# A change to a kernel

A Trainium2 kernel in Tile. Each change is traced through the code before it is run; then its result is given, and at the end why.

## The inputs

From the reference program:

~~~python
kernel_name = 'mk_adaln_d1_jaxref_r4_b07c2d'
_drawn_inputs = setup_inputs
def setup_inputs(seed: int=0):
    np.random.seed(seed)
    _w = jnp.asarray
    def _L0_attn_setup():
        import jax, jax.numpy as jnp
        import numpy as np
        B, P, D = (8, 256, 256)
        H, N = (16, 64)
        key = jax.random.key(seed)
        k1, k2, k3 = jax.random.split(key, 3)
        inputs = jax.random.normal(k1, (B, P, D), dtype=jnp.float32)
        w_qkv = jax.random.normal(k2, (H, 3, D, N), dtype=jnp.float32) * 0.05
        w_o = jax.random.normal(k3, (N * H, D), dtype=jnp.float32) * 0.05
        return {'inputs': inputs, 'w_qkv': w_qkv, 'w_o': w_o}
    _L0_attn_in = _L0_attn_setup()
    def _L0_ffn_setup():
        import jax, jax.numpy as jnp
        import numpy as np
        B, S, HID, DFF, E, K = (4, 512, 256, 1024, 8, 512)
        key = jax.random.key(seed)
        ks = jax.random.split(key, 4)
        sc_h = 1.0 / np.sqrt(HID)
        sc_f = 1.0 / np.sqrt(DFF)
        return {'x': jax.random.normal(ks[0], (B, S, HID), jnp.float32), 'router_w': jax.random.normal(ks[1], (HID, E), jnp.float32) * sc_h, 'router_b': jnp.zeros((E,), jnp.float32), 'w1': jax.random.normal(ks[2], (E, HID, DFF), jnp.float32) * sc_h, 'b1': jnp.zeros((E, DFF), jnp.float32), 'w2': jax.random.normal(ks[3], (E, DFF, HID), jnp.float32) * sc_f, 'b2': jnp.zeros((E, HID), jnp.float32)}
    _L0_ffn_in = _L0_ffn_setup()
    _L0_c = _w((lambda *s: np.random.randn(*s).astype(np.float32) * 0.05)(8, 256))
    _L0_wmod = _w((lambda *s: np.random.randn(*s).astype(np.float32) * 0.05)(256, 6 * 256) * 256 ** (-0.5))
    _d = {'L0_attn_inputs': _L0_attn_in['inputs'], 'L0_attn_w_qkv': _L0_attn_in['w_qkv'], 'L0_attn_w_o': _L0_attn_in['w_o'], 'L0_ffn_router_w': _L0_ffn_in['router_w'], 'L0_ffn_router_b': _L0_ffn_in['router_b'], 'L0_ffn_w1': _L0_ffn_in['w1'], 'L0_ffn_b1': _L0_ffn_in['b1'], 'L0_ffn_w2': _L0_ffn_in['w2'], 'L0_ffn_b2': _L0_ffn_in['b2'], 'L0_c': _L0_c, 'L0_wmod': _L0_wmod}
    _x0 = _d['L0_attn_inputs']
    _d['L0_attn_inputs'] = jax.random.normal(jax.random.fold_in(jax.random.key(seed), 1), (8, 1024, 256), dtype=_x0.dtype)
    del _x0
    return _d
def setup_inputs(seed=0):
    import zlib
    import numpy as np
    out = dict(_drawn_inputs(seed))
    spreads = {'L0_ffn_router_b': (0.0, 2.0), 'L0_ffn_b1': (0.0, 2.0), 'L0_ffn_b2': (0.0, 2.0)}
    factors = {'L0_attn_w_qkv': 3.036, 'L0_attn_w_o': 3.014}
    for name, (base, spread) in spreads.items():
        noise = np.random.default_rng([zlib.crc32(name.encode()), seed]).standard_normal(out[name].shape)
        drawn = base * np.exp(spread * noise) if base else spread * noise
        out[name] = jnp.asarray(drawn.astype(out[name].dtype))
    for name, factor in factors.items():
        out[name] = (out[name] * factor).astype(out[name].dtype)
    return out
~~~

## The kernel

This version passes the check below.

~~~python
from contextlib import ExitStack
import concourse.bass as bass
import concourse.tile as tile
from concourse import mybir
from concourse._compat import with_exitstack
from concourse.masks import make_identity, make_upper_triangular
F32 = mybir.dt.float32
BF16 = mybir.dt.bfloat16
I32 = mybir.dt.int32
AF = mybir.ActivationFunctionType
ALU = mybir.AluOpType
AX = mybir.AxisListType
PSUM = bass.MemoryType.PSUM
DRAM = bass.MemoryType.DRAM
P = 128
EPS = 1e-5
@with_exitstack
def adaln_block(
    ctx: ExitStack,
    tc: tile.TileContext,
    x: bass.AP,
    w_qkv: bass.AP,
    w_o: bass.AP,
    router_w: bass.AP,
    router_b: bass.AP,
    w1: bass.AP,
    b1: bass.AP,
    w2: bass.AP,
    b2: bass.AP,
    c: bass.AP,
    wmod: bass.AP,
    out: bass.AP,
):
    nc = tc.nc
    B, S, D = x.shape
    H, _, _, N = w_qkv.shape
    E, _, F = w1.shape
    K = 512
    KC = D // P
    NT = S // P
    NTT = B * NT
    NP = H // 2
    QB = 512
    FC = F // P
    KT = K // P
    ROW = D + E
    WIDE = ROW + D
    scale = 1.0 / N**0.5
    const = ctx.enter_context(tc.tile_pool(name="const", bufs=1))
    dram = ctx.enter_context(tc.tile_pool(name="dram", bufs=1, space=DRAM))
    ident = const.tile([P, P], F32, name="ident")
    make_identity(nc, ident)
    ones = const.tile([P, P], F32, name="ones")
    nc.gpsimd.memset(ones, 1.0)
    mhalf = const.tile([P, 1], F32, name="mhalf")
    nc.gpsimd.memset(mhalf, -0.5)
    rw = const.tile([P, KC, E], F32, name="rw")
    rb = const.tile([P, E], F32, name="rb")
    ident_b = const.tile([P, P], BF16, name="ident_b")
    nc.vector.tensor_copy(ident_b, ident)
    three = const.tile([P, P], BF16, name="three")
    nc.vector.memset(three, 0.0)
    for j in range(2):
        nc.vector.memset(three[j * N : j * N + 3, :], 1.0)
    b1_sb = const.tile([P, E, FC], F32, name="b1_sb")
    scores = const.tile([P, KT, E, NTT // KT], F32, name="scores")
    modT = const.tile([P, 2 * KC, B], F32, name="modT")
    steps_of = const.tile([P, 16, 4], I32, name="steps_of")
    mod_d = dram.tile([B, 3 * D], F32, name="mod_d")
    gb_d = dram.tile([B, D], F32, name="gb_d")
    rows_d = dram.tile([B * S, WIDE], F32, name="rows_d")
    def rstd_of(pool, mv, n, name):
        ve = pool.tile([P, n], F32, tag="ve", name=f"ve_{name}")
        nc.gpsimd.tensor_scalar(ve, mv[:, :, 1], EPS, 1.0, op0=ALU.add, op1=ALU.mult)
        rs = pool.tile([P, n], F32, tag="rs", name=f"rs_{name}")
        nc.gpsimd.tensor_tensor(rs, ve, mhalf[:, :1].to_broadcast([P, n]), ALU.pow)
        return rs
    def stats_of(pool, src, n, name):
        mv = pool.tile([P, n, nc.vector.BN_AGGR_DIM], F32, tag="mv", name=f"mv_{name}")
        for i in range(n):
            st = pool.tile([P, nc.vector.BN_STATS_DIM], F32, tag="st", name=f"st_{name}_{i}")
            nc.vector.bn_stats(st, src[:, i, :])
            nc.vector.bn_aggr(mv[:, i, :], st)
        return mv
    NSU = B * NP * 2
    PB = 16
    QH = QB // 2
    LAG = 6
    attn = ExitStack()
    wp = attn.enter_context(tc.tile_pool(name="wts", bufs=1))
    work = attn.enter_context(tc.tile_pool(name="work", bufs=2))
    small = attn.enter_context(tc.tile_pool(name="small", bufs=4))
    ps_s = attn.enter_context(tc.tile_pool(name="ps_s", bufs=2, space=PSUM))
    ps_b = attn.enter_context(tc.tile_pool(name="ps_b", bufs=1, space=PSUM))
    ps_av = attn.enter_context(tc.tile_pool(name="ps_av", bufs=1, space=PSUM))
    ps_m = attn.enter_context(tc.tile_pool(name="ps_m", bufs=1, space=PSUM))
    H0 = 4
    wqs = [wp.tile([P, KC, 3, n, N], F32, name=f"wq{i}") for i, n in enumerate((H0, H - H0))]
    wo = wp.tile([P, NP, D], F32, name="wo")
    parts_of = [wp.tile([P, 4, 2, N], BF16, name=f"parts{i}") for i in range(2)]
    def wq_of(k, a, h, n=1):
        i, h0 = (0, h) if h < H0 else (1, h - H0)
        return wqs[i][:, k, a, h0] if n == 1 else wqs[i][:, k, a, h0 : h0 + n, :]
    def wq_load(eng, i, a):
        heads = slice(0, H0) if i == 0 else slice(H0, H)
        for k in range(KC):
            eng.dma_start(
                wqs[i][:, k, a],
                w_qkv[heads, a, k * P : (k + 1) * P, :].rearrange("h p n -> p h n"),
            )
    c_sb = small.tile([B, D], F32, tag="row", name="c_sb", bufs=6)
    nc.scalar.dma_start(c_sb, c)
    wm = [work.tile([P, KC, 2 * D], F32, tag=t, name=f"wm{i}", bufs=n)
          for i, (t, n) in enumerate((("p", PB), ("ot", 2), ("ot", 2)))]
    def wm_load(eng, i):
        eng.dma_start(
            wm[i], wmod[:, 2 * i * D : 2 * (i + 1) * D].rearrange("(k p) m -> p k m", p=P)
        )
    wm_load(nc.scalar, 0)
    x_first = []
    for i in range(2):
        t = work.tile([P, NT // 2, D], F32, tag="p", name=f"x_first{i}", bufs=PB)
        nc.sync.dma_start(
            t, x[0, i * S // 2 : (i + 1) * S // 2, :].rearrange("(t p) d -> p t d", p=P)
        )
        x_first.append(t)
    def late_loads():
        for a in (2, 1, 0):
            wq_load(nc.sync, 1, a)
        for i in (1, 2):
            wm_load(nc.sync, i)
        nc.sync.dma_start(wo, w_o.rearrange("(i p) d -> p i d", p=P))
        nc.sync.dma_start(rw, router_w.rearrange("(k p) e -> p k e", p=P))
        nc.sync.dma_start(rb, router_b.rearrange("(o e) -> o e", o=1).to_broadcast([P, E]))
        nc.sync.dma_start(b1_sb, b1.rearrange("e (f p) -> p e f", p=P))
    sT = small.tile([P, KC, B], F32, tag="dq", name="sT", bufs=2)
    mod_row = []
    def mod_silu():
        pt = ps_m.tile([P, KC, B], F32, tag="mm", name="pt")
        for k in range(KC):
            nc.tensor.transpose(pt[:, k, :], c_sb[:, k * P : (k + 1) * P], ident[:B, :B])
        nc.scalar.activation(sT, pt, AF.Exp, scale=-1.0)
        nc.vector.tensor_scalar_add(sT, sT, 1.0)
        nc.vector.reciprocal(sT, sT)
        nc.vector.tensor_mul(sT, sT, pt)
    def mod_columns():
        pm = ps_av.tile([P, 2 * KC, B], F32, tag="av", name="pm")
        for m in range(2 * KC):
            for k in range(KC):
                nc.tensor.matmul(
                    pm[:, m, :], wm[0][:, k, m * P : (m + 1) * P], sT[:, k, :],
                    start=(k == 0), stop=(k == KC - 1),
                )
        nc.vector.tensor_copy(modT[:, :KC, :], pm[:, :KC, :])
        nc.vector.tensor_scalar_add(modT[:, KC:, :], pm[:, KC:, :], 1.0)
    def mod_rows(i):
        if i == 0:
            mod_row.append(work.tile([B, 4 * D], F32, tag="rb", name="mrow", bufs=1))
        mrow = mod_row[0]
        pr = ps_m.tile([B, 2 * D], F32, tag="mm", name=f"pr{i}")
        for k in range(KC):
            nc.tensor.matmul(
                pr, sT[:, k, :], wm[1 + i][:, k, :], start=(k == 0), stop=(k == KC - 1)
            )
        nc.scalar.copy(mrow[:, 2 * i * D : (2 * i + 2) * D], pr)
        if i == 0:
            return
        nc.vector.tensor_scalar_add(mrow[:, 2 * D : 3 * D], mrow[:, 2 * D : 3 * D], 1.0)
        for i in (0, 3):
            g = mrow[:, i * D : (i + 1) * D]
            sign = small.tile([B, D], F32, tag="ox", name=f"sign{i}", bufs=3)
            nc.vector.tensor_scalar(sign, g, 0.0, 2.0, op0=ALU.is_ge, op1=ALU.mult)
            size = small.tile([B, D], F32, tag="at", name=f"size{i}", bufs=2)
            nc.vector.scalar_tensor_tensor(size, g, -1.0, g, op0=ALU.mult, op1=ALU.max)
            nc.vector.tensor_scalar_max(size, size, 0.25)
            nc.vector.scalar_tensor_tensor(g, sign, -1.0, size, op0=ALU.add, op1=ALU.mult)
        nc.sync.dma_start(mod_d, mrow[:, : 3 * D])
        nc.sync.dma_start(gb_d, mrow[:, 3 * D :])
    hTs, mods, qks, vs, oTs = {}, {}, {}, {}, {}
    tops, turned, rows_of, less, probs, sums, avs = {}, {}, {}, {}, {}, {}, {}
    oT_d = [dram.tile([NP, P, S], F32, name=f"oT_d{b}") for b in range(B)]
    steps = {}
    def at(g, where, f, *args):
        steps.setdefault((g, where), []).append((f, args))
    def run(g, where):
        for f, args in steps.pop((g, where), ()):
            f(*args)
    ln_x = {}
    def bank(shape, name, start=False):
        if start:
            return ps_s.tile(shape, F32, tag="s", name=name)
        return ps_m.tile(shape, F32, tag="mm", name=name)
    def ln_load(b, t):
        ln_x[b, t] = small.tile([P, 2, D], F32, tag="lnx", name=f"lnx{b}_{t}", bufs=2)
        nc.sync.dma_start(
            ln_x[b, t], x[b, 2 * t * P : (2 * t + 2) * P, :].rearrange("(i p) d -> p i d", p=P)
        )
    def ln_stats(b, t):
        ln_x[b, t] = ln_x[b, t], stats_of(small, ln_x[b, t], 2, f"a{b}_{t}")
    def ln_first(t):
        ln_x[0, t] = x_first[t // 2][:, 2 * (t % 2) : 2 * (t % 2) + 2, :]
        ln_stats(0, t)
    def ln_norm(b, t):
        xt, mv = ln_x[b, t]
        rs = rstd_of(small, mv, 2, f"a{b}_{t}")
        for i in range(2):
            eng = nc.vector if b == 0 else nc.gpsimd
            eng.tensor_scalar(
                xt[:, i, :], xt[:, i, :], mv[:, i, 0:1], rs[:, i : i + 1],
                op0=ALU.subtract, op1=ALU.mult,
            )
    def ln_out(b, t):
        if t == 0:
            hTs[b] = work.tile([P, KC, S], F32, tag="hT", name=f"hT{b}")
        xt = ln_x.pop((b, t))[0]
        pt = bank([P, KC, 2 * P], f"ptx{b}_{t}", (b, t) in ((0, 0), (0, 1)))
        if b == 0:
            for k in range(KC):
                for i in range(2):
                    nc.tensor.transpose(
                        pt[:, k, i * P : (i + 1) * P], xt[:, i, k * P : (k + 1) * P], ident
                    )
                nc.scalar.activation(
                    hTs[b][:, k, 2 * t * P : (2 * t + 2) * P], pt[:, k, :], AF.Identity,
                    bias=modT[:, k, b : b + 1], scale=modT[:, KC + k, b : b + 1],
                )
            return
        for k in range(KC):
            for i in range(2):
                for m in range(2):
                    c0 = k * P + m * N
                    nc.tensor.matmul(
                        pt[m * N : (m + 1) * N, k, i * P : (i + 1) * P],
                        xt[:, i, c0 : c0 + N], ident, start=True, stop=True,
                    )
        for k in range(KC):
            nc.vector.tensor_scalar(
                hTs[b][:, k, 2 * t * P : (2 * t + 2) * P], pt[:, k, :],
                modT[:, KC + k, b : b + 1], modT[:, k, b : b + 1],
                op0=ALU.mult, op1=ALU.add,
            )
    def ln_task(b, t, g):
        at(g - 4, "load", ln_load, b, t)
        at(g - 2, "post", ln_stats, b, t)
        at(g - 1, "pool", ln_norm, b, t)
        at(g, "m2", ln_out, b, t)
    def qk_task(b, p, i):
        a, half = (1, i) if i < 2 else (0, i - 2)
        if half == 0:
            qks[b, p, a] = work.tile([P, S], F32, tag="qk"[a], name=f"qk{a}_{b}_{p}")
        pq = bank([P, 512], f"pq{b}_{p}_{i}", (b, p) == (0, 0) and i % 2 == 0)
        sl = slice(half * 512, half * 512 + 512)
        for k in range(KC):
            for m in range(2):
                nc.tensor.matmul(
                    pq[m * N : (m + 1) * N, :], wq_of(k, a, 2 * p + m), hTs[b][:, k, sl],
                    start=(k == 0), stop=(k == KC - 1),
                )
        if a == 0:
            nc.scalar.mul(qks[b, p, a][:, sl], pq, scale)
        else:
            nc.scalar.copy(qks[b, p, a][:, sl], pq)
    def v_task(b, g, t):
        if t == 0:
            vs[b, g] = work.tile([P, NT, 4 * N], F32, tag="v", name=f"v{b}_{g}")
        pv = ps_m.tile([P, 2, 4 * N], F32, tag="mm", name=f"pv{b}_{g}_{t}")
        for i in range(2):
            for k in range(KC):
                for m in range(2):
                    t0 = (2 * t + i) * P + m * N
                    nc.tensor.matmul(
                        pv[m * N : (m + 1) * N, i, :], hTs[b][:, k, t0 : t0 + N],
                        wq_of(k, 2, 4 * g, 4),
                        start=(k == 0), stop=(k == KC - 1),
                    )
        nc.scalar.copy(vs[b, g][:, 2 * t : 2 * t + 2, :], pv)
    def unit(u):
        return u // (2 * NP), u // 2 % NP, u % 2
    def scores_mm(u, c):
        b, p, h = unit(u)
        qt, kt = qks[b, p, 0], qks[b, p, 1]
        ps = ps_s.tile([P, 2, QB], F32, tag="s", name=f"s{u}_{c}")
        for j in range(2):
            r = slice(j * N, (j + 1) * N)
            nc.tensor.matmul(
                ps[:, j, :], kt[r, c * P : (c + 1) * P], qt[r, h * QB : (h + 1) * QB],
                start=True, stop=True,
            )
        return ps
    def scores_out(u, c, ps):
        probs[u, c] = work.tile([P, 2, QB], F32, tag="p", name=f"p{u}_{c}", bufs=PB)
        nc.scalar.copy(probs[u, c], ps)
        if c == 0:
            return
        if c == 1:
            tops[u] = work.tile([P, 2, QB], F32, tag="top", name=f"top{u}", bufs=1)
        nc.vector.tensor_tensor(tops[u], probs[u, 0] if c == 1 else tops[u], ps, ALU.max)
    def max_turn(u):
        top = tops.pop(u)
        turned[u] = ps_s.tile([P, 8, P], F32, tag="s", name=f"tt{u}")
        for j in range(2):
            for t in range(4):
                nc.tensor.transpose(
                    turned[u][:, 4 * j + t, :], top[:, j, t * P : (t + 1) * P], ident
                )
    def split_max(u):
        tt = turned.pop(u)
        nm = tt[:, :2, :8]
        nc.vector.tensor_reduce(nm[:, 0, :], tt, AX.X, ALU.max, negate=True)
        part = [
            parts_of[u % 2][:, :, :, i].rearrange("p t j -> p j t") for i in range(3)
        ]
        whole, rest = (nm[:, i, :].rearrange("p (j t) -> p j t", j=2) for i in range(2))
        nc.vector.tensor_copy(part[0], whole)
        nc.vector.tensor_sub(rest, whole, part[0])
        nc.vector.tensor_copy(part[1], rest)
        nc.vector.tensor_sub(part[2], rest, part[1])
    def max_rows(u):
        pn = ps_m.tile([P, QB], BF16, tag="mm", name=f"pn{u}")
        for t in range(4):
            for j in range(2):
                nc.tensor.transpose(
                    pn[j * N : (j + 1) * N, t * P : (t + 1) * P],
                    parts_of[u % 2][:, t, j, :], ident_b,
                )
        rows_of[u] = work.tile([P, QB], BF16, tag="nr", name=f"nr{u}")
        nc.scalar.copy(rows_of[u], pn)
    def max_spread(u):
        less[u] = ps_b.tile([P, 2, QB], F32, tag="less", name=f"less{u}")
        rows = rows_of.pop(u)
        for j in range(2):
            r = slice(j * N, (j + 1) * N)
            nc.tensor.matmul(less[u][:, j, :], three[r, :], rows[r, :], start=True, stop=True)
    def subtract(u, c):
        nc.vector.tensor_tensor(probs[u, c], probs[u, c], less[u], ALU.add)
    def exp_of(u, c):
        nc.scalar.activation(probs[u, c], probs[u, c], AF.Exp)
    def values_mm(u, c):
        b, p, h = unit(u)
        if c == 0:
            avs[u] = ps_av.tile([P, QB], F32, tag="av", name=f"av{u}")
        v, pT = vs[b, p // 2], probs[u, c]
        for j in range(2):
            hh = 2 * (p % 2) + j
            nc.tensor.matmul(
                avs[u][j * N : (j + 1) * N, :], v[:, c, hh * N : (hh + 1) * N], pT[:, j, :],
                start=(c == 0), stop=(c == NT - 1),
            )
    def values_out(u):
        b, p, h = unit(u)
        if h == 0:
            oTs[b, p] = work.tile([P, S], F32, tag="oT", name=f"oT{b}_{p}", bufs=2)
        nc.scalar.copy(oTs[b, p][:, h * QB : (h + 1) * QB], avs.pop(u))
    def add_up(u, i):
        pts = [probs.pop((u, 2 * i + k)) for k in range(2)]
        if i == 0:
            sums[u] = work.tile([P, 2, QB], F32, tag="acc", name=f"acc{u}")
            nc.gpsimd.tensor_tensor(sums[u], pts[0], pts[1], ALU.add)
        else:
            for pt in pts:
                nc.gpsimd.tensor_tensor(sums[u], sums[u], pt, ALU.add)
    den_d, rden_d = {}, {}
    at_hand = {(B - 1, p): None for p in (NP - 2, NP - 1)}
    def den_out(u):
        pd = ps_m.tile([P, QH], F32, tag="mm", name=f"pd{u}")
        den_mm(pd, sums.pop(u))
        den_store(u, pd)
    def den_mm(pd, src, start=True, stop=True):
        for j in range(2):
            for i in range(2):
                r = (2 * j + i) * 32
                nc.tensor.matmul(
                    pd[r : r + 32, :], ones[:, :32], src[:, j, i * QH : (i + 1) * QH],
                    start=start, stop=stop, tile_position=(0, r),
                )
    def den_store(u, pd):
        b, p, h = unit(u)
        den = small.tile([P, QH], F32, tag="den", name=f"den{u}", bufs=2)
        nc.scalar.copy(den, pd)
        if h == 0:
            den_d[b, p] = dram.tile([2, S], F32, name=f"den_d{b}_{p}")
        nc.sync.dma_start(
            den_d[b, p][:, h * QB : (h + 1) * QB].rearrange("j (i q) -> j i q", i=2),
            den[::32, :],
        )
    dens = {}
    def den_load(b, p):
        dens[b, p] = small.tile([P, 2 * S // P], F32, tag="dq", name=f"dq{b}_{p}", bufs=2)
        nc.sync.dma_start(
            dens[b, p], den_d.pop((b, p)).rearrange("j s -> (j s)").rearrange("(p c) -> p c", p=P)
        )
    def den_inv(b, p):
        nc.vector.reciprocal(dens[b, p], dens[b, p])
        rd = dram.tile([2, S], F32, name=f"rden_d{b}_{p}")
        nc.sync.dma_start(
            rd.rearrange("j s -> (j s)").rearrange("(p c) -> p c", p=P), dens.pop((b, p))
        )
        rden_d[b, p] = rd
    def den_spread(b, p):
        dens[b, p] = work.tile([P, S], F32, tag="rb", name=f"rb{b}_{p}", bufs=1)
        rd = rden_d.pop((b, p))
        for j in range(2):
            nc.sync.dma_start(
                dens[b, p][j * N : (j + 1) * N, :], rd[j : j + 1, :].to_broadcast([N, S])
            )
    def den_mul(b, p):
        oT = oTs.pop((b, p))
        if (b, p) == (B - 1, NP - 1):
            nc.vector.tensor_mul(oT, oT, dens.pop((b, p)))
        else:
            nc.gpsimd.tensor_tensor(oT, oT, dens.pop((b, p)), ALU.mult)
        if (b, p) in at_hand:
            at_hand[b, p] = oT
        else:
            nc.sync.dma_start(oT_d[b][p], oT)
    o_x, o_h, o_t = {}, {}, {}
    def out_load(b, t):
        if t == 0:
            mods[b] = work.tile([P, 3, D], F32, tag="mod", name=f"mod{b}", bufs=1)
            nc.sync.dma_start(
                mods[b].rearrange("p m d -> p (m d)"),
                mod_d[b : b + 1, :].to_broadcast([P, 3 * D]),
            )
        o_x[b, t] = small.tile([P, 1, D], F32, tag="ox", name=f"ox{b}_{t}", bufs=3)
        nc.sync.dma_start(o_x[b, t][:, 0, :], x[b, t * P : (t + 1) * P, :])
        o_t[b, t] = work.tile([P, NP, P], F32, tag="ot", name=f"ot{b}_{t}")
        nc.sync.dma_start(
            o_t[b, t], oT_d[b][:, :, t * P : (t + 1) * P].rearrange("n p s -> p n s")
        )
    def out_proj(pool, b, t):
        n = f"{b}_{t}"
        po = pool.tile([P, D], F32, tag="mm", name=f"po{n}")
        ot = o_t.pop((b, t))
        for p in range(NP):
            for m in range(2):
                nc.tensor.matmul(
                    po[m * N : (m + 1) * N, :], ot[:, p, m * N : (m + 1) * N], wo[:, p, :],
                    start=(p == 0), stop=(p == NP - 1),
                )
        out_add(b, t, po)
    def out_add(b, t, po):
        n = f"{b}_{t}"
        x1 = o_x[b, t]
        tmp = small.tile([P, D], F32, tag="at", name=f"at{n}", bufs=2)
        nc.vector.tensor_mul(tmp, po, mods[b][:, 0, :])
        nc.vector.tensor_add(x1[:, 0, :], x1[:, 0, :], tmp)
        nc.sync.dma_start(out[b, t * P : (t + 1) * P, :], x1[:, 0, :])
        o_h[b, t] = stats_of(small, x1, 1, f"b{n}")
    def out_norm(b, t):
        n = f"{b}_{t}"
        mv = o_h[b, t]
        rs = rstd_of(small, mv, 1, f"b{n}")
        x1 = o_x.pop((b, t))[:, 0, :]
        row = small.tile([P, ROW], F32, tag="row", name=f"row{n}", bufs=6)
        h2 = row[:, :D]
        eng = nc.vector if b == B - 1 else nc.gpsimd
        eng.tensor_scalar(h2, x1, mv[:, 0, 0:1], rs, op0=ALU.subtract, op1=ALU.mult)
        nc.gpsimd.tensor_mul(h2, h2, mods[b][:, 2, :])
        nc.gpsimd.tensor_add(h2, h2, mods[b][:, 1, :])
        o_h[b, t] = row
    def out_turn(pool, b, t, tag="mm"):
        n = f"{b}_{t}"
        pt = pool.tile([P, 2, KC, P], F32, tag=tag, name=f"pth{n}")
        for i in range(2):
            h2 = o_h[b, t + i]
            for k in range(KC):
                for m in range(2):
                    c0 = k * P + m * N
                    nc.tensor.matmul(
                        pt[m * N : (m + 1) * N, i, k, :], h2[:, c0 : c0 + N], ident,
                        start=True, stop=True,
                    )
        h2T = small.tile([P, 2, KC, P], F32, tag="h2T", name=f"h2T{n}", bufs=1)
        nc.scalar.copy(h2T, pt)
        o_x[b, t] = h2T
    def out_route(pool, b, t, tag="mm"):
        n = f"{b}_{t}"
        h2T = o_x.pop((b, t))
        pl = pool.tile([P, 2, E], F32, tag=tag, name=f"pl{n}")
        for i in range(2):
            for k in range(KC):
                for m in range(2):
                    nc.tensor.matmul(
                        pl[m * N : (m + 1) * N, i, :], h2T[:, i, k, m * N : (m + 1) * N],
                        rw[:, k, :], start=(k == 0), stop=(k == KC - 1),
                    )
        lg = small.tile([P, 2, E], F32, tag="lg", name=f"lg{n}")
        nc.vector.tensor_add(lg, pl, rb.unsqueeze(1).to_broadcast([P, 2, E]))
        nm = small.tile([P, 2], F32, tag="rnm", name=f"rnm{n}")
        nc.vector.tensor_reduce(nm, lg, AX.X, ALU.max, negate=True)
        o_x[b, t] = lg, nm
    def out_exp(b, t):
        n = f"{b}_{t}"
        lg, nm = o_x[b, t]
        ex = small.tile([P, 2, E], F32, tag="ex", name=f"ex{n}")
        for i in range(2):
            nc.scalar.activation(ex[:, i, :], lg[:, i, :], AF.Exp, bias=nm[:, i : i + 1])
        o_x[b, t] = ex
    def out_score(b, t):
        n = f"{b}_{t}"
        ex = o_x.pop((b, t))
        den = small.tile([P, 2], F32, tag="rden2", name=f"rd{n}")
        nc.vector.tensor_reduce(den, ex, AX.X, ALU.add)
        nc.vector.reciprocal(den, den)
        for i in range(2):
            row = o_h[b, t + i]
            nc.vector.tensor_scalar_mul(row[:, D:], ex[:, i, :], den[:, i : i + 1])
    def out_store(b, t):
        tt = b * NT + t
        for i in range(2):
            row = o_h.pop((b, t + i))
            ct, ci = divmod(tt + i, KT)
            nc.gpsimd.tensor_copy(scores[:, ci, :, ct], row[:, D:])
            nc.sync.dma_start(rows_d[(tt + i) * P : (tt + i + 1) * P, :ROW], row)
    def gates(b):
        nc.sync.dma_start(
            rows_d[b * S : (b + 1) * S, ROW:], gb_d[b : b + 1, :].to_broadcast([S, D])
        )
    def last_load(t):
        b = B - 1
        o_t[b, t] = work.tile([P, NP - 2, P], F32, tag="p", name=f"ot{b}_{t}", bufs=PB)
        nc.sync.dma_start(
            o_t[b, t], oT_d[b][: NP - 2, :, t * P : (t + 1) * P].rearrange("n p s -> p n s")
        )
    taken = set()
    def free_slot(g, behind=False):
        while g in taken or g % 4 == 0 or behind != (g % 4 == 3):
            g += 1
        taken.add(g)
        return g
    for t in range(NT // 2):
        at(-2 if t < 2 else -1, "m1", ln_out, 0, t)
        ln_task(1, t, free_slot(39 + 4 * t, True))
    for i, g in ((0, -2), (2, -2), (1, -1), (3, 0)):
        at(g, "m1", qk_task, 0, 0, i)
    for t, g in enumerate((-1, 0, 1)):
        at(g, "m1", v_task, 0, 0, t)
    for b in range(B):
        for p in range(NP):
            P0 = 8 * (b * NP + p)
            for i, g in enumerate((-7, -6, -5, -2)):
                if P0:
                    at(P0 + g, "m1", qk_task, b, p, i)
            if p % 2 == 0:
                for t, g in enumerate((-9, -3, -1, 5)):
                    if P0 or g > 0:
                        at(P0 + g, "m1", v_task, b, p // 2, t)
            if (b, p) == (B - 1, NP - 1):
                continue
            at(P0 + 17, "load", den_load, b, p)
            at(P0 + 18, "post", den_inv, b, p)
            at(P0 + 19, "load", den_spread, b, p)
            at(P0 + 20, "pool", den_mul, b, p)
        if b + 1 < B:
            if b + 2 < B:
                for t in range(NT // 2):
                    ln_task(b + 2, t, free_slot(64 * (b + 1) + 39 + 4 * t, True))
            for t in range(NT):
                g = free_slot(64 * (b + 1) + 19 + 4 * t, True)
                at(g - 2, "load", out_load, b, t)
                at(g, "m2", out_proj, ps_m, b, t)
                at(g + 1, "pool", out_norm, b, t)
                if t % 2:
                    g = free_slot(g + 2, True)
                    at(g, "m2", out_turn, ps_m, b, t - 1)
                    g = free_slot(g + 1)
                    at(g, "m2", out_route, ps_m, b, t - 1)
                    at(g + 1, "post", out_exp, b, t - 1)
                    at(g + 2, "post", out_score, b, t - 1)
                    at(g + 3, "pool", out_store, b, t - 1)
    for u in range(NSU):
        at(4 * u + 4, "m1", max_rows, u)
        if u < NSU - 1:
            at(4 * u + 12, "m2", den_out, u)
    for b in range(B):
        at(64 * b + 30, "load", gates, b)
    for i in range(2):
        at(2 + i, "m2", mod_rows, i)
    for t in range(NT):
        at(4 * NSU + (3 if t < NT // 2 else 4), "load", last_load, t)
    with tc.manual_schedule():
        mod_silu()
        for a in (1, 0, 2):
            wq_load(nc.scalar, 0, a)
        late_loads()
        ln_first(0)
        ln_first(1)
        ln_norm(0, 0)
        mod_columns()
        for t in range(2, NT // 2):
            ln_first(t)
            ln_norm(0, t - 1)
        ln_norm(0, NT // 2 - 1)
        for t in parts_of:
            nc.vector.memset(t, 0.0)
        nc.gpsimd.memset(steps_of, 0)
        nc.gpsimd.iota(steps_of[:, 14, :], pattern=[[1, 4]], base=0, channel_multiplier=0)
        for s in range(14):
            nc.vector.tensor_scalar(
                steps_of[:, s, :], steps_of[:, 14, :], 28 - 2 * s, None, op0=ALU.logical_shift_left
            )
        g = -2
        while g < 4 * NSU + LAG or steps:
            u, gm = divmod(g, 4)
            run(g, "load")
            if gm == 1 and 0 < u <= NSU:
                max_spread(u - 1)
            u1, gm1 = divmod(g - LAG + 1, 4)
            late = [(u1, 2 * gm1 + i) for i in range(2) if 0 <= u1 < NSU]
            for uc in late[: 1 if gm == 3 else 2]:
                subtract(*uc)
            if 0 <= u < NSU:
                for c in (2 * gm, 2 * gm + 1):
                    scores_out(u, c, scores_mm(u, c))
            if gm == 3 and late:
                subtract(*late[1])
            run(g, "m1")
            run(g, "post")
            for uc in late:
                exp_of(*uc)
            u1, gm1 = divmod(g - LAG, 4)
            if 0 <= u1 < NSU:
                for c in (2 * gm1, 2 * gm1 + 1):
                    values_mm(u1, c)
                    if u1 == NSU - 1:
                        if c == 0:
                            pd_last = ps_s.tile([P, QH], F32, tag="s", name="pd_last")
                        den_mm(pd_last, probs.pop((u1, c)), start=(c == 0), stop=(c == NT - 1))
                if gm1 == 3:
                    values_out(u1)
                if u1 < NSU - 1:
                    add_up(u1, gm1)
            if gm == 3 and 0 <= u < NSU:
                max_turn(u)
                split_max(u)
            run(g, "pool")
            run(g, "m2")
            g += 1
        b = B - 1
        den_store(NSU - 1, pd_last)
        den_load(b, NP - 1)
        den_inv(b, NP - 1)
        den_spread(b, NP - 1)
        mods[b] = work.tile([P, 3, D], F32, tag="mod", name=f"mod{b}", bufs=1)
        nc.sync.dma_start(
            mods[b].rearrange("p m d -> p (m d)"), mod_d[b : b + 1, :].to_broadcast([P, 3 * D])
        )
        for i in range(2):
            xs = work.tile([P, 4, D], F32, tag="p", name=f"xs{i}", bufs=PB)
            nc.sync.dma_start(
                xs, x[b, i * 4 * P : (i + 1) * 4 * P, :].rearrange("(t p) d -> p t d", p=P)
            )
            for t in range(4):
                o_x[b, 4 * i + t] = xs[:, t : t + 1, :]
        pos = []
        for pool, tag, n in (
            (ps_s, "s", 2), (ps_b, "less", 2), (ps_m, "mm", 1), (ps_av, "av", 1), (ps_s, "s", 2)
        ):
            po = pool.tile([P, n, 512], F32, tag=tag, name=f"po_last{len(pos)}")
            pos += [po[:, i, :D] for i in range(n)]
        def add_pair(t, p, src):
            for m in range(2):
                nc.tensor.matmul(
                    pos[t][m * N : (m + 1) * N, :], src[:, m * N : (m + 1) * N],
                    wo[:, p, :], start=(p == 0), stop=(p == NP - 1),
                )
        for t in range(NT):
            for p in range(NP - 1):
                if p < NP - 2:
                    add_pair(t, p, o_t[b, t][:, p, :])
                else:
                    add_pair(t, p, at_hand[b, p][:, t * P : (t + 1) * P])
        den_mul(b, NP - 1)
        for t in range(NT):
            add_pair(t, NP - 1, at_hand[b, NP - 1][:, t * P : (t + 1) * P])
        for s in range(NT + 5):
            if s < NT:
                out_add(b, s, pos[s])
            if 1 <= s < NT + 1:
                out_norm(b, s - 1)
            if s % 2 == 0 and 2 <= s < NT + 2:
                out_turn(*((ps_s, b, 0, "s") if s == 2 else (ps_m, b, s - 2)))
            if s % 2 and 3 <= s < NT + 3:
                out_route(ps_b, b, s - 3, tag="less")
                out_exp(b, s - 3)
            if s % 2 == 0 and 4 <= s < NT + 4:
                out_score(b, s - 4)
                out_store(b, s - 4)
    assert not steps, sorted(steps)
    attn.close()
    wts = ctx.enter_context(tc.tile_pool(name="ewts", bufs=4))
    ex_w = {}
    def load_expert(e):
        w1_sb = wts.tile([P, KC, F], F32, tag="w1", name=f"w1_{e}")
        nc.sync.dma_start(w1_sb, w1[e].rearrange("(k p) f -> p k f", p=P))
        w2_sb = wts.tile([P, FC, D], F32, tag="w2", name=f"w2_{e}")
        nc.scalar.dma_start(w2_sb, w2[e].rearrange("(f p) d -> p f d", p=P))
        ex_w[e] = w1_sb, w2_sb
    for e in range(4):
        load_expert(e)
    rt = ctx.enter_context(tc.tile_pool(name="route", bufs=1))
    C = NTT // KT
    lo = rt.tile([P, KT, E, C], I32, name="lo")
    hi = rt.tile([P, KT, E, C], I32, name="hi")
    iota_lo = rt.tile([P, P], F32, name="iota_lo")
    iota_hi = rt.tile([P, KT], F32, name="iota_hi")
    part = rt.tile([P, 1], F32, name="part")
    first = rt.tile([P, KT, C], F32, name="first")
    b2_sb = rt.tile([P, E, D], F32, name="b2_sb")
    nc.sync.dma_start(
        b2_sb.rearrange("p e d -> p (e d)"),
        b2.rearrange("(o e) d -> o (e d)", o=1).to_broadcast([P, E * D]),
    )
    with tc.tile_pool(name="search", bufs=2) as se, tc.tile_pool(
        name="pos", bufs=1
    ) as po_, tc.tile_pool(name="se_ps", bufs=2, space=PSUM) as sps, tc.tile_pool(
        name="pos_ps", bufs=1, space=PSUM
    ) as pps:
        for dst, pattern, mult in (
            (iota_lo, [[1, P]], 0), (iota_hi, [[1, KT]], 0), (part, [[0, 1]], 1),
            (first, [[P, KT], [P * KT, C]], 0),
        ):
            i = po_.tile(list(dst.shape), I32, name=f"i_{dst.name}")
            nc.gpsimd.iota(i, pattern=pattern, base=0, channel_multiplier=mult)
            nc.gpsimd.tensor_copy(dst, i)
        whole = po_.tile([P, E, C], F32, name="whole")
        nc.gpsimd.memset(whole, 1.0)
        for base, sign in ((0, 1), (C - 1, -1)):
            nc.gpsimd.affine_select(
                out=whole, in_=whole, pattern=[[-sign * C, E], [0, C]], base=base,
                channel_multiplier=sign, compare_op=ALU.is_ge, fill=0.0,
            )
        whole = whole.rearrange("p e c -> p (e c)")
        earlier = po_.tile([P, P], F32, name="earlier")
        make_upper_triangular(nc, earlier, 1.0, diag=False)
        nc.gpsimd.tensor_mul(earlier, earlier, whole)
        zeros = po_.tile([P, K], F32, name="zeros")
        nc.gpsimd.memset(zeros, 0.0)
        p_sc = pps.tile([P, KT, P], F32, name="p_sc")
        for i in range(KT):
            nc.tensor.transpose(
                p_sc[:, i, :], scores[:, i].rearrange("p e c -> p (e c)"), ident
            )
        sc = po_.tile([P, K], F32, name="sc")
        nc.vector.tensor_copy(sc, p_sc.rearrange("p i t -> p (i t)"))
        cand = se.tile([P, 4], I32, tag="cand", name="cand")
        nc.vector.tensor_copy(cand, steps_of[:, 0, :])
        for s in range(15):
            bit = 28 - 2 * s
            cnt = se.tile([P, 3], F32, tag="cnt", name=f"cnt{s}")
            for k in range(3):
                above = se.tile([P, K], F32, tag="above", name=f"above{s}_{k}")
                nc.vector.tensor_scalar(
                    above, sc, cand.bitcast(F32)[:, k + 1 : k + 2], 0.0,
                    op0=ALU.is_ge, op1=ALU.add, accum_out=cnt[:, k : k + 1],
                )
            pc = sps.tile([P, 3], F32, tag="pc", name=f"pc{s}")
            nc.tensor.matmul(pc, whole, cnt, start=True, stop=True)
            base = se.tile([P, 4], I32, tag="base", name=f"base{s}")
            nc.vector.tensor_tensor(
                base, cand[:, :1].to_broadcast([P, 4]), steps_of[:, s + 1, :], ALU.bitwise_or
            )
            ge = se.tile([P, 3], F32, tag="ge", name=f"ge{s}")
            num = se.tile([P, 1], F32, tag="num", name=f"num{s}")
            nc.vector.tensor_scalar(
                ge, pc, float(K), 0.0, op0=ALU.is_ge, op1=ALU.add, accum_out=num
            )
            inc = se.tile([P, 1], I32, tag="inc", name=f"inc{s}")
            nc.vector.tensor_scalar(inc, num, float(1 << bit), None, op0=ALU.mult)
            cand = se.tile([P, 4], I32, tag="cand", name=f"cand{s}")
            nc.vector.tensor_tensor(
                cand, base, inc.to_broadcast([P, 4]), ALU.bitwise_or
            )
        thr = cand.bitcast(F32)[:, :1]
        gt = po_.tile([P, K], F32, name="gt")
        eq = po_.tile([P, K], F32, name="eq")
        n2 = po_.tile([P, 2], F32, name="n2")
        for m, i, op in ((eq, 1, ALU.is_equal), (gt, 0, ALU.is_gt)):
            nc.vector.tensor_scalar(
                m, sc, thr, 0.0, op0=op, op1=ALU.add, accum_out=n2[:, i : i + 1]
            )
        p_n = pps.tile([P, 2], F32, name="p_n")
        nc.tensor.matmul(p_n[:, 1:2], earlier, n2[:, 1:2], start=True, stop=True)
        nc.tensor.matmul(p_n[:, 0:1], whole, n2[:, 0:1], start=True, stop=True)
        up = po_.tile([P, K], F32, name="up")
        nc.vector.tensor_tensor_scan(up, zeros, eq, 0.0, ALU.add, ALU.add)
        rest = po_.tile([P, 1], F32, name="rest")
        nc.vector.tensor_scalar(rest, p_n[:, 0:1], -1.0, float(K), op0=ALU.mult, op1=ALU.add)
        nc.vector.tensor_sub(rest, rest, p_n[:, 1:2])
        nc.vector.scalar_tensor_tensor(eq, up, rest, eq, op0=ALU.is_le, op1=ALU.mult)
        nc.vector.tensor_add(gt, gt, eq)
        nc.vector.tensor_tensor_scan(up, zeros, gt, 0.0, ALU.add, ALU.add)
        p_up = pps.tile([P, 1], F32, name="p_up")
        nc.tensor.matmul(p_up, earlier, up[:, K - 1 :], start=True, stop=True)
        off = po_.tile([P, 1], F32, name="off")
        nc.vector.tensor_copy(off, p_up)
        nc.vector.scalar_tensor_tensor(up, up, off, gt, op0=ALU.add, op1=ALU.mult)
        p_no = pps.tile([P, KT, P], F32, name="p_no")
        for i in range(KT):
            nc.tensor.transpose(p_no[:, i, :], up[:, i * P : (i + 1) * P], ident)
        slot = po_.tile([P, KT, E, C], I32, name="slot")
        nc.vector.tensor_scalar_add(
            slot, p_no.rearrange("p i (e c) -> p i e c", e=E), -1.0
        )
        nc.vector.tensor_single_scalar(lo, slot, P - 1, op=ALU.bitwise_and)
        nc.vector.tensor_single_scalar(
            hi, slot, P.bit_length() - 1, op=ALU.arith_shift_right
        )
    ew = ctx.enter_context(tc.tile_pool(name="ework", bufs=2))
    ps_ids = ctx.enter_context(tc.tile_pool(name="ps_ids", bufs=1, space=PSUM))
    ps_x = ctx.enter_context(tc.tile_pool(name="ps_x", bufs=2, space=PSUM))
    ps_h = ctx.enter_context(tc.tile_pool(name="ps_h", bufs=3, space=PSUM))
    ps_o = ctx.enter_context(tc.tile_pool(name="ps_o", bufs=2, space=PSUM))
    out_rows = out.rearrange("b s d -> (b s) d")
    chosen = {}
    def entries(e):
        at_hi = ew.tile([P, KT, C, KT], F32, tag="at_hi", name=f"at_hi{e}")
        nc.vector.tensor_tensor(
            at_hi, hi[:, :, e, :].unsqueeze(3).to_broadcast([P, KT, C, KT]),
            iota_hi.unsqueeze(1).unsqueeze(1).to_broadcast([P, KT, C, KT]), ALU.is_equal,
        )
        ids = ew.tile([P, KT, C, 2 * KT], BF16, tag="ids", name=f"ids{e}")
        nc.vector.tensor_tensor(
            ids[:, :, :, :KT], at_hi, first.unsqueeze(3).to_broadcast([P, KT, C, KT]), ALU.mult
        )
        nc.vector.tensor_scalar(ids[:, :, :, KT:], at_hi, part, None, op0=ALU.mult)
        chosen[e] = ids, ps_ids.tile([P, 2 * KT], F32, tag="pi", name=f"pi{e}")
    def choose(e, i):
        ids, pi = chosen[e]
        hot = ew.tile([P, C, P], BF16, tag="hot", name=f"hot{e}_{i}")
        nc.vector.tensor_tensor(
            hot,
            iota_lo.unsqueeze(1).to_broadcast([P, C, P]),
            lo[:, i, e, :].unsqueeze(2).to_broadcast([P, C, P]),
            ALU.is_equal,
        )
        for c_ in range(C):
            nc.tensor.matmul(
                pi, hot[:, c_, :], ids[:, i, c_, :],
                start=(i == 0 and c_ == 0), stop=(i == KT - 1 and c_ == C - 1),
            )
    def gather(e):
        pi = chosen[e][1]
        parts = ew.tile([P, 2 * KT], F32, tag="parts", name=f"parts{e}")
        nc.vector.tensor_copy(parts, pi)
        tok = ew.tile([P, KT], I32, tag="tok", name=f"tok{e}")
        nc.vector.tensor_add(tok, parts[:, :KT], parts[:, KT:])
        rows = []
        for j in range(KT):
            row = ew.tile([P, WIDE], F32, tag=f"row{j}", name=f"erow{e}_{j}")
            nc.gpsimd.indirect_dma_start(
                out=row, out_offset=None, in_=rows_d,
                in_offset=bass.IndirectOffsetOnAxis(ap=tok[:, j : j + 1], axis=0),
            )
            rows.append(row)
        chosen[e] = tok, rows
    def turn(e):
        tok, rows = chosen[e]
        xT = ew.tile([P, KC, K], F32, tag="xT", name=f"xT{e}")
        for k in range(KC):
            px = ps_x.tile([P, K], F32, tag="px", name=f"px{e}_{k}")
            for j in range(KT):
                nc.tensor.transpose(
                    px[:, j * P : (j + 1) * P], rows[j][:, k * P : (k + 1) * P], ident
                )
            nc.vector.tensor_copy(xT[:, k, :], px)
        h1 = ew.tile([P, FC, K], F32, tag="h1", name=f"h1_{e}")
        chosen[e] = tok, rows, xT, h1
    def inner(e, f):
        tok, rows, xT, h1 = chosen[e]
        ph = ps_h.tile([P, K], F32, tag="ph", name=f"ph{e}_{f}")
        for k in range(KC):
            nc.tensor.matmul(
                ph, ex_w[e][0][:, k, f * P : (f + 1) * P], xT[:, k, :],
                start=(k == 0), stop=(k == KC - 1),
            )
        nc.scalar.activation(h1[:, f, :], ph, AF.Relu, bias=b1_sb[:, e, f : f + 1])
    def outer(e, j):
        tok, rows, xT, h1 = chosen[e]
        po = ps_o.tile([P, D], F32, tag="po", name=f"peo{e}_{j}")
        for f in range(FC):
            nc.tensor.matmul(
                po, h1[:, f, j * P : (j + 1) * P], ex_w[e][1][:, f, :],
                start=(f == 0), stop=(f == FC - 1),
            )
        eo = ew.tile([P, D], F32, tag="eo", name=f"eo{e}_{j}", bufs=4)
        nc.vector.tensor_add(eo, po, b2_sb[:, e, :])
        nc.vector.scalar_tensor_tensor(
            eo, eo, rows[j][:, D + e : D + e + 1], rows[j][:, ROW:], op0=ALU.mult, op1=ALU.mult
        )
        nc.gpsimd.indirect_dma_start(
            out=out_rows,
            out_offset=bass.IndirectOffsetOnAxis(ap=tok[:, j : j + 1], axis=0),
            in_=eo, in_offset=None, compute_op=ALU.add,
        )
    with tc.manual_schedule():
        entries(0)
        for i in range(KT):
            choose(0, i)
        gather(0)
        turn(0)
        for e in range(E):
            more = e + 1 < E
            if more:
                entries(e + 1)
            for f in range(FC):
                inner(e, f)
                if more and f in (1, 3, 4, 6):
                    choose(e + 1, (1, 3, 4, 6).index(f))
            if more:
                gather(e + 1)
            for j in range(KT):
                outer(e, j)
                if more and j == 2:
                    turn(e + 1)
            if e + 4 < E:
                load_expert(e + 4)
_INS = [
    "L0_attn_inputs", "L0_attn_w_qkv", "L0_attn_w_o", "L0_ffn_router_w", "L0_ffn_router_b",
    "L0_ffn_w1", "L0_ffn_b1", "L0_ffn_w2", "L0_ffn_b2", "L0_c", "L0_wmod",
]
_OUTS = [((8, 1024, 256), "float32")]
def kernel(**inputs):
    import numpy as _np
    import concourse.bacc as _bacc
    import concourse.tile as _tile
    from concourse import mybir as _mybir
    from concourse.bass_utils import run_bass_kernel_spmd as _run
    nc = _bacc.Bacc("TRN2", target_bir_lowering=False, num_devices=1)
    arrays, args = {}, []
    for name in _INS:
        a = _np.ascontiguousarray(inputs[name])
        arrays[f"in_{name}_dram"] = a
        args.append(nc.dram_tensor(f"in_{name}_dram", a.shape, _mybir.dt.from_np(a.dtype), kind="ExternalInput").ap())
    for i, (shape, dtype) in enumerate(_OUTS):
        dt = _mybir.dt.from_np(_np.dtype(dtype))
        args.append(nc.dram_tensor(f"out_{i}_dram", shape, dt, kind="ExternalOutput").ap())
    with _tile.TileContext(nc) as tc:
        adaln_block(tc, *args)
    r = _run(nc, [arrays], core_ids=[0])
    got = tuple(r.results[0][f"out_{i}_dram"] for i in range(len(_OUTS)))
    return got[0]
~~~

## The check

Each version is built for the chip and then run in the instruction-level simulator with its race detector on. The run must end, and the outputs must be finite and agree with the reference within bounds. A version can fail by a data race, a semaphore race, a deadlock, NaN or inf, wrong values, a read of memory that it has not written, or a refusal by the build. The simulator fills memory that was never written with NaN and refuses most reads of bytes that still belong to an earlier tile. Tile gives a tile its slot at its first write; tiles of one tag take their slots in the order in which the code first writes them, while other ready work may be reordered; a deadlock over slots is found when the kernel is built.

## Change 1, to the kernel above

~~~diff
--- before.py
+++ after.py
@@ -453,8 +453,7 @@
         x1 = o_x.pop((b, t))[:, 0, :]
         row = small.tile([P, ROW], F32, tag="row", name=f"row{n}", bufs=6)
         h2 = row[:, :D]
-        eng = nc.vector if b == B - 1 else nc.gpsimd
-        eng.tensor_scalar(h2, x1, mv[:, 0, 0:1], rs, op0=ALU.subtract, op1=ALU.mult)
+        nc.gpsimd.tensor_scalar(h2, x1, mv[:, 0, 0:1], rs, op0=ALU.subtract, op1=ALU.mult)
         nc.gpsimd.tensor_mul(h2, h2, mods[b][:, 2, :])
         nc.gpsimd.tensor_add(h2, h2, mods[b][:, 1, :])
         o_h[b, t] = row
@@ -464,6 +463,9 @@
         for i in range(2):
             h2 = o_h[b, t + i]
             for k in range(KC):
+                if b == B - 1:
+                    nc.tensor.transpose(pt[:, i, k, :], h2[:, k * P : (k + 1) * P], ident)
+                    continue
                 for m in range(2):
                     c0 = k * P + m * N
                     nc.tensor.matmul(
@@ -516,6 +518,14 @@
         nc.sync.dma_start(
             rows_d[b * S : (b + 1) * S, ROW:], gb_d[b : b + 1, :].to_broadcast([S, D])
         )
+    def last_gates():
+        b = B - 1
+        mods[b] = work.tile([P, 3, D], F32, tag="mod", name=f"mod{b}", bufs=1)
+        nc.sync.dma_start(
+            mods[b].rearrange("p m d -> p (m d)"), mod_d[b : b + 1, :].to_broadcast([P, 3 * D])
+        )
+        for p in range(NP):
+            nc.gpsimd.tensor_tensor(wo[:, p, :], wo[:, p, :], mods[b][:, 0, :], ALU.mult)
     def last_load(t):
         b = B - 1
         o_t[b, t] = work.tile([P, NP - 2, P], F32, tag="p", name=f"ot{b}_{t}", bufs=PB)
@@ -576,6 +586,7 @@
         at(64 * b + 30, "load", gates, b)
     for i in range(2):
         at(2 + i, "m2", mod_rows, i)
+    at(4 * NSU + 4, "pool", last_gates)
     for t in range(NT):
         at(4 * NSU + (3 if t < NT // 2 else 4), "load", last_load, t)
     with tc.manual_schedule():
@@ -622,10 +633,6 @@
             if 0 <= u1 < NSU:
                 for c in (2 * gm1, 2 * gm1 + 1):
                     values_mm(u1, c)
-                    if u1 == NSU - 1:
-                        if c == 0:
-                            pd_last = ps_s.tile([P, QH], F32, tag="s", name="pd_last")
-                        den_mm(pd_last, probs.pop((u1, c)), start=(c == 0), stop=(c == NT - 1))
                 if gm1 == 3:
                     values_out(u1)
                 if u1 < NSU - 1:
@@ -637,14 +644,13 @@
             run(g, "m2")
             g += 1
         b = B - 1
+        pd_last = ps_m.tile([P, QH], F32, tag="mm", name="pd_last")
+        for c in range(NT):
+            den_mm(pd_last, probs.pop((NSU - 1, c)), start=(c == 0), stop=(c == NT - 1))
         den_store(NSU - 1, pd_last)
         den_load(b, NP - 1)
         den_inv(b, NP - 1)
         den_spread(b, NP - 1)
-        mods[b] = work.tile([P, 3, D], F32, tag="mod", name=f"mod{b}", bufs=1)
-        nc.sync.dma_start(
-            mods[b].rearrange("p m d -> p (m d)"), mod_d[b : b + 1, :].to_broadcast([P, 3 * D])
-        )
         for i in range(2):
             xs = work.tile([P, 4, D], F32, tag="p", name=f"xs{i}", bufs=PB)
             nc.sync.dma_start(
@@ -673,19 +679,40 @@
         den_mul(b, NP - 1)
         for t in range(NT):
             add_pair(t, NP - 1, at_hand[b, NP - 1][:, t * P : (t + 1) * P])
+        def last_norm(t):
+            x1 = o_x[b, t]
+            nc.vector.tensor_add(x1[:, 0, :], x1[:, 0, :], pos[t])
+            nc.sync.dma_start(out[b, t * P : (t + 1) * P, :], x1[:, 0, :])
+            mv = stats_of(small, x1, 1, f"b{b}_{t}")
+            o_h[b, t] = mv, rstd_of(small, mv, 1, f"b{b}_{t}")
+        def last_shift(t):
+            mv, rs = o_h[b, t]
+            sh = small.tile([P, 1], F32, tag="ve", name=f"sh_b{b}_{t}")
+            nc.vector.scalar_tensor_tensor(
+                sh, mv[:, :, 0], -1.0, rs, op0=ALU.mult, op1=ALU.mult
+            )
+            row = small.tile([P, ROW], F32, tag="row", name=f"row{b}_{t}", bufs=6)
+            h2 = row[:, :D]
+            nc.scalar.activation(h2, o_x.pop((b, t))[:, 0, :], AF.Identity, bias=sh, scale=rs)
+            nc.gpsimd.tensor_mul(h2, h2, mods[b][:, 2, :])
+            if t % 2 == 0:
+                nc.gpsimd.tensor_add(h2, h2, mods[b][:, 1, :])
+            o_h[b, t] = row
         for s in range(NT + 5):
+            if s % 2 and 5 <= s < NT + 5:
+                out_exp(b, s - 5)
+                out_score(b, s - 5)
+                out_store(b, s - 5)
             if s < NT:
-                out_add(b, s, pos[s])
+                last_norm(s)
             if 1 <= s < NT + 1:
-                out_norm(b, s - 1)
-            if s % 2 == 0 and 2 <= s < NT + 2:
-                out_turn(*((ps_s, b, 0, "s") if s == 2 else (ps_m, b, s - 2)))
+                last_shift(s - 1)
             if s % 2 and 3 <= s < NT + 3:
-                out_route(ps_b, b, s - 3, tag="less")
-                out_exp(b, s - 3)
+                h2 = o_h[b, s - 2][:, :D]
+                nc.vector.tensor_add(h2, h2, mods[b][:, 1, :])
             if s % 2 == 0 and 4 <= s < NT + 4:
-                out_score(b, s - 4)
-                out_store(b, s - 4)
+                out_turn(*((ps_s, b, 0, "s") if s == 4 else (ps_m, b, s - 4)))
+                out_route(ps_b, b, s - 4, tag="less")
     assert not steps, sorted(steps)
     attn.close()
     wts = ctx.enter_context(tc.tile_pool(name="ewts", bufs=4))
~~~

### Trace

1. Hunks in order.
- `out_norm`: the engine choice goes; always `nc.gpsimd`.
- `out_turn`: for b == 7, one full transpose per (i, k) into `pt[:, i, k, :]` replaces two 64-column matmuls.
- `last_gates`: new; allocates `mods[7]` (tag "mod", bufs=1), loads it, and scales `wo` in place on gpsimd.
- `at(4 * NSU + 4, "pool", last_gates)`: runs at g = 516.
- Loop: the `den_mm(pd_last, ...)` calls and the "s" tile go.
- After the loop: `pd_last` in `ps_m` tag "mm" (one buffer), eight `den_mm`; the old `mods[b]` load goes.
- Tail: `last_norm`, `last_shift`, a reordered loop; `sh` shares tag "ve".

2. Does any batch 0..6 projection still read `wo` after scaling? NSU = 8*8*2 = 128, so 4*NSU = 512. Batch 6 starts at 64*7+19 = 467. Batch 5, with `ln_task` slots 423, 427, 431, 435 taken, ends its last turn at 463, so 467 is free. Running `free_slot` with `behind` true gives projections 467, 471, turn 475, then 479, 483, turn 487, then 491, 495, turn 499, then 503, 507, turn 511. The route is at 513, exp 514, score 515, store 516. The last `out_proj` is at g = 507, nine steps before 516. The gpsimd write follows the matmul reads in the code, and Tile tracks that write-after-read. Every later use of `wo` is `add_pair`, for batch 7 alone.

3. Does step 516 run? The loop covers g < 518. `run(516, "pool")` holds `den_mul(7, 6)` (P0 = 496, plus 20), batch 6's `out_store`, and `last_gates`. `assert not steps` holds.

4. Is "mod" free for `mods[7]`? `mods[6]` is last read by `out_add(6, 7)` at 507 and by `out_norm(6, 7)` at 508. Both precede 516, so the single slot has a release ahead of the new DMA. The contents come from `mod_d`, stored by `mod_rows` at g = 3.

5. Is scaling `wo` the same arithmetic? `wo` is [128, 8, 256], with the output column d last. `mods[7][:, 0, :]` is the gate row repeated on all 128 partitions. The product over columns commutes with the sum over p. `last_norm` then adds `pos[t]` without a gate, so the gate is applied once. Both gpsimd operands are in SBUF, which is legal; the Trainium skill's PSUM page bars gpsimd only from PSUM.

6. `probs` and tag "p", 16 slots. Units 126 and 127 fill 16. `add_up(126, i)` runs at g = 510..513. `last_load` takes four tiles at 515 and four at 516, which fit in the slots of unit 126. Unit 127's eight now stay until the `den_mm` loop after g = 517. `xs0` and `xs1` are first written after that loop in the code, so their releases are already ahead of them. There is no slot cycle.

Their exponentials: `late` for u1 = 127 covers g = 513..516, so all eight are written before `den_mm` reads them. `add_up` skips unit 127, so `probs.pop((NSU - 1, c))` finds every key.

7. `pd_last` in "mm". The previous tenant is `pd126` from `den_out` at 516, copied out by `den_store`. The next is `po_last4`, allocated after `den_store(NSU - 1, pd_last)`. Each turnover has its reader first. Four groups share the bank, on partitions 0, 32, 64, 96. Could one start clear another? The Trainium skill's PSUM page gives the zero region as bank × written quadrants, so each c == 0 start clears only its own quadrant. Trips c = 0, c = 4 and c = 7 accumulate in order.

8. Banks for `pos`: `po0` in "s" holds 0, 1; "less" holds 2, 3; "mm" holds 4; "av" holds 5; the second "s" holds 6, 7. `less[127]` is last read at 516, and `avs[127]` is copied at 517. Both are earlier. PSUM totals 4+2+1+1 = 8 banks, unchanged.

9. Tail loop, s = 0..12.
- s = 0: `last_norm(0)`.
- s = 1: norm 1, shift 0.
- s = 3: norm 3, shift 2, vector add to row 1.
- s = 4: norm 4, shift 3, `out_turn(0)` in "s", `out_route(0)` in "less". `pos` 0, 1 were read by s = 1 and 2, 3 by s = 3, so both slots have their release.
- s = 5: exp, score, store of 0; norm 5; shift 4; add to row 3.
- s = 6: `out_turn(2)` in "mm"; pos 4 was read at s = 4.
- s = 9: shift 8 does not exist? The range `1 <= s < NT + 1` is s = 1..8, so s = 8 shifts 7. At s = 9 the add reaches row 7.
- s = 10: turn 6 and route 6. s = 11: exp, score and store of 6.

Even rows get the shift on gpsimd and odd rows on vector: 1, 3, 5, 7 at s = 3, 5, 7, 9. No row misses it or gets it twice, and each is complete before its turn at t+4 or t+3.

10. Dictionary reuse: `o_x[b, t]` is the xs slice until `last_shift(t)` pops it at t+1; `out_turn` writes the key at t+4. `o_h[b, t]` is a pair, then the row before the odd add indexes it. Types match at every reader.

11. Slots in the tail. "row" has six: four rows exist after s = 4; the store of 0 and 1 at s = 5 precedes row 4, so the count never passes four. "ve" has four: ve0, ve1, sh0, ve2, sh1. Each ve ends at the pow and each sh at its activation, both issued before a fifth successor. "rs" and "mv" live one extra trip against four slots. `h2T` has one slot, read by the route in the same trip.

Can vector and gpsimd block each other? At trip s, vector's `sh` waits for the pow of s-1, which gpsimd issued one trip earlier. The odd add waits for the multiply of s-2, also earlier. No wait points forward in code order.

12. Operands. `sh` = mean * -1 * rs, with `mv[:, :, 0]` and `rs` both [128, 1]. The activation gives rs*x - mean*rs, the intended normalisation; scale and bias are [128, 1] pointers, which ScalarE takes. `tensor_add(x1, x1, pos[t])` has one PSUM input. The transpose is fp32 in, fp32 out, 128×128, and yields the same layout as the two 64-row halves. Nothing accumulates in that bank.

13. Rounding: folding the gate and the fused normalisation move results by fp32 rounding. Could top-512 choice flip? Only for near ties at a threshold; a small residual risk.

14. Forecast: no fault found. The riskiest access is the in-place write of `wo`, closed by the last `out_proj(6, 7)` at g = 507 against `at(4 * NSU + 4, "pool", last_gates)`. The change should pass; a flipped selection would be the likeliest surprise.

Verdict before the run: it passes the check (chance of passing: 88 in 100).

### Result

The version passed the check. It also gave the right result on a Trainium2 chip.

## Why change 1 passed

A near version deadlocked:

~~~text
DeadlockException: Deadlock detected!
Tile row7_6_24297 (needed by I-24298, InstActivation from kernel.py::695) is waiting for a slot of tag 'row' of pool 'small' (bufs=6); all of that tag's slots are held by row7_0_24190, row7_1_24204, row7_2_24218, row7_3_24232, row7_4_24246, row7_5_24280.
If the tiles on a line above must be live at the same time, raise bufs= for their tag or give some of them another tag.
  line 959, in kernel: with _tile.TileContext(nc) as tc:
~~~

From that version to this one:

~~~diff
--- before.py
+++ after.py
@@ -685,6 +685,7 @@
             nc.sync.dma_start(out[b, t * P : (t + 1) * P, :], x1[:, 0, :])
             mv = stats_of(small, x1, 1, f"b{b}_{t}")
-            rs = small.tile([P, 1], F32, tag="rs", name=f"rs_b{b}_{t}")
-            nc.vector.tensor_scalar(rs, mv[:, :, 1], EPS, -0.5, op0=ALU.add, op1=ALU.pow)
+            o_h[b, t] = mv, rstd_of(small, mv, 1, f"b{b}_{t}")
+        def last_shift(t):
+            mv, rs = o_h[b, t]
             sh = small.tile([P, 1], F32, tag="ve", name=f"sh_b{b}_{t}")
             nc.vector.scalar_tensor_tensor(
@@ -693,19 +694,24 @@
             row = small.tile([P, ROW], F32, tag="row", name=f"row{b}_{t}", bufs=6)
             h2 = row[:, :D]
-            nc.scalar.activation(h2, x1[:, 0, :], AF.Identity, bias=sh, scale=rs)
+            nc.scalar.activation(h2, o_x.pop((b, t))[:, 0, :], AF.Identity, bias=sh, scale=rs)
             nc.gpsimd.tensor_mul(h2, h2, mods[b][:, 2, :])
-            nc.gpsimd.tensor_add(h2, h2, mods[b][:, 1, :])
+            if t % 2 == 0:
+                nc.gpsimd.tensor_add(h2, h2, mods[b][:, 1, :])
             o_h[b, t] = row
-        for s in range(NT + 6):
+        for s in range(NT + 5):
+            if s % 2 and 5 <= s < NT + 5:
+                out_exp(b, s - 5)
+                out_score(b, s - 5)
+                out_store(b, s - 5)
             if s < NT:
                 last_norm(s)
+            if 1 <= s < NT + 1:
+                last_shift(s - 1)
+            if s % 2 and 3 <= s < NT + 3:
+                h2 = o_h[b, s - 2][:, :D]
+                nc.vector.tensor_add(h2, h2, mods[b][:, 1, :])
             if s % 2 == 0 and 4 <= s < NT + 4:
                 out_turn(*((ps_s, b, 0, "s") if s == 4 else (ps_m, b, s - 4)))
                 out_route(ps_b, b, s - 4, tag="less")
-            if s % 2 and 5 <= s < NT + 5:
-                out_exp(b, s - 5)
-            if s % 2 == 0 and 6 <= s < NT + 6:
-                out_score(b, s - 6)
-                out_store(b, s - 6)
     assert not steps, sorted(steps)
     attn.close()
~~~

The tail was most easily broken at tag "row", which has `bufs=6`. A row's slot is released only after all its accessors, the last being the DMA in `out_store`; Tile makes a tile's release depend on all its accessors, and the message shows all six slots still held.

In this version the loop opens with `out_exp`, `out_score` and `out_store(b, s - 5)`, and `last_shift(s - 1)` comes later. Rows 0 to 3 exist after s = 4. At s = 5 rows 0 and 1 are stored, then row 4 is written. Four are live at most.

In the near version `last_norm(s)` wrote row s itself, so rows 0 to 5 filled all six slots by s = 5. At s = 6 `last_norm(6)` came first, and `out_store(b, s - 6)` for rows 0 and 1 stood at the end of that trip. The message names this: `row7_6` wanted by an InstActivation, the slots held by `row7_0` to `row7_5`. One likely closing edge is GpSimd: `tensor_mul` on row 6 stands before the `tensor_copy` in `out_store(b, 0)`, and waits for that activation. The message does not print the edge.

The folded gate also holds: `wo` is scaled at g = 516, after the last `out_proj(6, 7)` at g = 507.

The trace in hindsight. Step 11 decided the case: its count of four live rows against six slots, with the store of 0 and 1 placed before row 4, is exactly what the near version lacked. Steps 2, 6, 8 and 9 recount correctly, including g = 467 to 511 for batch 6 and the `pos` reads ahead of each reused bank. Step 14 named the write of `wo` as riskiest, whereas the near run shows the row slots were the tighter place. The doubt in step 13 about a flipped selection is settled for this input by the check, and on the chip by the right result there.

To carry over. When a software-pipelined tail moves where a tile is first written or last read, count the tiles live per tag at each trip, and check that the releasing store stands in the code before the write that reuses its slot.
